# A change to a kernel

A Trainium2 kernel in raw Bass. Each change is traced through the code before it is run; then its result is given, and at the end why.

## The inputs

From the reference program:

~~~python
kernel_name = 'mk_recurrent_d1_jaxref_r8_c84225'
_drawn_inputs = setup_inputs
def setup_inputs(seed: int=0):
    np.random.seed(seed)
    _w = jnp.asarray
    def _L0_attn_setup():
        import jax, jax.numpy as jnp
        import numpy as np
        H = 16
        EPS = 1e-12
        def _l2norm(t):
            n = jnp.sqrt(jnp.sum(t * t, axis=-1, keepdims=True))
            return t / jnp.maximum(n, EPS)
        key = jax.random.key(seed)
        ks = jax.random.split(key, 7)
        B, L, D = (2, 256, 128)
        s = 0.02
        return {'x': jax.random.normal(ks[0], (B, L, D), dtype=jnp.float32), 'Wq': jax.random.normal(ks[1], (D, D), dtype=jnp.float32) * s, 'Wk': jax.random.normal(ks[2], (D, D), dtype=jnp.float32) * s, 'Wv': jax.random.normal(ks[3], (D, D), dtype=jnp.float32) * s, 'Wo': jax.random.normal(ks[4], (D, D), dtype=jnp.float32) * s, 'Wb': jax.random.normal(ks[5], (D, H), dtype=jnp.float32) * s, 'bb': jnp.zeros((H,), dtype=jnp.float32)}
    _L0_attn_in = _L0_attn_setup()
    def _L0_ffn_setup():
        import jax, jax.numpy as jnp
        import numpy as np
        B, S, D, F, E = (8, 128, 128, 512, 8)
        EPS = 1e-05
        key = jax.random.key(seed)
        ks = jax.random.split(key, 4)
        s = 0.02
        return {'input_features': jax.random.normal(ks[0], (B, S, D), jnp.float32), 'centroids': jax.random.normal(ks[1], (E, D), jnp.float32) * 0.1, 'ln_g': jnp.ones((E, D), jnp.float32), 'ln_b': jnp.zeros((E, D), jnp.float32), 'w1': jax.random.normal(ks[2], (E, D, F), jnp.float32) * s, 'b1': jnp.zeros((E, F), jnp.float32), 'w2': jax.random.normal(ks[3], (E, F, D), jnp.float32) * s, 'b2': jnp.zeros((E, D), jnp.float32)}
    _L0_ffn_in = _L0_ffn_setup()
    _d = {'L0_attn_x': _L0_attn_in['x'], 'L0_attn_Wq': _L0_attn_in['Wq'], 'L0_attn_Wk': _L0_attn_in['Wk'], 'L0_attn_Wv': _L0_attn_in['Wv'], 'L0_attn_Wo': _L0_attn_in['Wo'], 'L0_attn_Wb': _L0_attn_in['Wb'], 'L0_attn_bb': _L0_attn_in['bb'], 'L0_ffn_centroids': _L0_ffn_in['centroids'], 'L0_ffn_ln_g': _L0_ffn_in['ln_g'], 'L0_ffn_ln_b': _L0_ffn_in['ln_b'], 'L0_ffn_w1': _L0_ffn_in['w1'], 'L0_ffn_b1': _L0_ffn_in['b1'], 'L0_ffn_w2': _L0_ffn_in['w2'], 'L0_ffn_b2': _L0_ffn_in['b2']}
    _x0 = _d['L0_attn_x']
    _d['L0_attn_x'] = jax.random.normal(jax.random.fold_in(jax.random.key(seed), 1), (8, 512, 128), dtype=_x0.dtype)
    del _x0
    return _d
def setup_inputs(seed=0):
    import zlib
    import numpy as np
    out = dict(_drawn_inputs(seed))
    spreads = {'L0_attn_bb': (0.0, 0.746),
     'L0_ffn_ln_g': (1.0, 0.6),
     'L0_ffn_ln_b': (0.0, 0.8),
     'L0_ffn_b1': (0.0, 0.8),
     'L0_ffn_b2': (0.0, 0.586)}
    factors = {'L0_attn_Wb': 5.661, 'L0_ffn_centroids': 3.4, 'L0_ffn_w1': 6.354, 'L0_ffn_w2': 4.988}
    for name, (base, spread) in spreads.items():
        noise = np.random.default_rng([zlib.crc32(name.encode()), seed]).standard_normal(out[name].shape)
        drawn = base * np.exp(spread * noise) if base else spread * noise
        out[name] = jnp.asarray(drawn.astype(out[name].dtype))
    for name, factor in factors.items():
        out[name] = (out[name] * factor).astype(out[name].dtype)
    return out
~~~

## The kernel

This version passes the check below. Parts that the changes do not touch are left out, as marked.

~~~python
from contextlib import ExitStack
import concourse.bass as bass
from concourse import mybir
F32 = mybir.dt.float32
BF16 = mybir.dt.bfloat16
I32 = mybir.dt.int32
ALU = mybir.AluOpType
ACT = mybir.ActivationFunctionType
AX = mybir.AxisListType
P = 128
D = 128
H, DH = 16, 8
SEQS, SEQ = 8, 512
NT = SEQS * SEQ // P
TPS = SEQ // P
E, F = 8, 512
FC = F // P
TOKENS = NT * P
SLOTS = NT + E - 1
LEAD = 3
ALL = SLOTS + LEAD
KVW = DH * H * DH
BANK = 512
CQ, CK, CV, CB, CA = 0, D, 2 * D, 3 * D, 3 * D + H
PW = CA + E
RX, RALPHA, RSC1, RSH1, RSC2, RSH2, RS = 0, D, D + 1, D + 2, D + 3, D + 4, D + 5
HALF_ROW = RS
RW = 2 * HALF_ROW
LN_EPS = 1e-5
NORM_EPS2 = 1e-24
NOWHERE = 8192.0
RB = 3
RG = 12
EARLY = 6
FIRST = 3
def build(nc, x, wq, wk, wv, wo, wb, bb, cent, ln_g, ln_b, w1, b1, w2, b2, out):
    rows_dram = nc.dram_tensor("token_rows", (TOKENS, RW), F32).ap()
    first_dram = nc.dram_tensor("token_rows_first_units", (TOKENS, HALF_ROW), F32).ap()
    xt = x.rearrange("s (j p) d -> p (s j) d", p=P)
    out_rows = out.rearrange("s l d -> (s l) d")
    ctx = ExitStack()
    with ctx:
        def sb(name, shape, dt=F32):
            return ctx.enter_context(nc.sbuf_tensor(name, shape, dt))
        def sem(name):
            return ctx.enter_context(nc.semaphore(name))
        row = sb("row", [P, NT, RW])
        proj = sb("proj", [P, NT, PW])
        wcat = sb("wcat", [D, PW])
        wo_sb = sb("wo_sb", [D, D])
        small = sb("small", [(3 + FC) * E, D])
        gb = sb("gb", [D, 2 * E])
        bb_bc = sb("bb_bc", [P, H])
        w1_sb = sb("w1_sb", [D, E, F])
        w2_sb = sb("w2_sb", [P, E, FC, D])
        b1_sb = sb("b1_sb", [P, E, FC])
        b2_sb = sb("b2_sb", [1, E, D])
        w1s = [sb(f"w1s{i}", [D, F]) for i in range(2)]
        ones_row = sb("ones_row", [1, P])
        col = sb("col", [P, D])
        colhead = sb("colhead", [P, H, DH])
        pidx = sb("pidx", [P, 1])
        pidx_i = sb("pidx_i", [P, 1], I32)
        phead_i = sb("phead_i", [P, 1], I32)
        phead = sb("phead", [P, 1])
        pplus = sb("pplus", [P, 1])
        rev = sb("rev", [P, E])
        steps = sb("steps", [P, NT])
        tileno = sb("tileno", [P, NT])
        slotno = sb("slotno", [P, ALL])
        ident = sb("ident", [P, P])
        tri = sb("tri", [P, P])
        before = sb("before", [P, P], BF16)
        ones = sb("ones", [P, P], BF16)
        same_head = sb("same_head", [P, P])
        st1 = sb("st1", [P, NT, 6])
        st2 = sb("st2", [P, NT, 6])
        mean1 = sb("mean1", [P, NT])
        var1 = sb("var1", [P, NT])
        mean2 = sb("mean2", [P, NT])
        var2 = sb("var2", [P, NT])
        tmp = sb("tmp", [P, NT])
        kv = sb("kv", [P, 2, KVW])
        xs = [sb("xs", [P, TPS, D]), kv[:, 0, 0:TPS * D].rearrange("p (j c) -> p j c", j=TPS)]
        qk = xs[0][:, :, :].rearrange("p (i a) c -> p i (a c)", i=2)
        xT = sb("xT", [D, 2, P])
        m = sb("m", [P, KVW])
        sq = [z.rearrange("p (j c) -> p j c", j=TPS) for z in (m[:, :], kv[:, 1, :])]
        ss = sb("ss", [P, NT, 2, H])
        rnorm = sb("rnorm", [P, NT, 2, H])
        mx = sb("mx", [P, NT])
        mw = sb("mw", [P, NT])
        oh_all = sb("oh", [P, NT + 1, E], BF16)
        oh = oh_all[:, 0:NT, :]
        pe8 = [sb(f"pe8{i}", [P, 4 + E]) for i in range(2)]
        pos = sb("pos", [P, NT])
        pos_i = sb("pos_i", [P, NT], I32)
        pa_i = sb("pa_i", [P, NT], I32)
        pb_i = sb("pb_i", [P, NT], I32)
        pa = sb("pa", [P, NT])
        pb = sb("pb", [P, NT])
        inv = sb("inv", [P, 2, ALL])
        nothing = sb("nothing", [P, ALL])
        tok = sb("tok", [P, ALL])
        past = sb("past", [P, ALL])
        gidx = sb("gidx", [P, ALL], I32)
        uidx = sb("uidx", [P, EARLY], I32)
        sidx = sb("sidx", [P, ALL], I32)
        scmp = sb("scmp", [1, ALL, E - 1])
        sexp = sb("sexp", [1, ALL])
        sexp_i = sb("sexp_i", [1, ALL], I32)
        WORK = max(RB * (F + 5 * D), NT * (3 * H + 2 * E + P // 2 + 3 * ALL // 2))
        work = sb("work", [P, WORK])
        used = [0]
        def part(words):
            used[0] += words
            assert used[0] <= WORK
            return work[:, used[0] - words:used[0]]
        logit = part(NT * H).rearrange("p (n h) -> p n h", n=NT)
        tmp_n = part(NT * 2 * H).rearrange("p (n a h) -> p n a h", n=NT, a=2)
        eq = part(NT * E).rearrange("p (n e) -> p n e", n=NT)
        cmp = part(NT * E).rearrange("p (e n) -> p e n", e=E)
        ohb = part(NT * P // 2).bitcast(BF16).rearrange("p (n c) -> p n c", n=NT)
        oha = part(NT * 3 * ALL // 2).bitcast(BF16).rearrange("p (a n s) -> p a n s", n=NT, a=3)
        apart = tmp_n[:, 0:P // (2 * H), :, :].rearrange("p n a h -> p (n a h)")
        attn = sb("attn", [P, 2, D])
        state = sb("state", [P, TPS - 1, D])
        qT = sb("qT", [P, 2, P])
        aT = xT
        rg = proj
        used[0] = 0
        xl, xlT, y, sg, o = (part(RB * D).rearrange("p (r c) -> p r c", r=RB) for _ in range(5))
        hT = part(RB * F).rearrange("p (r c t) -> p r c t", r=RB, c=FC)
        xn = proj[:, RG:2 * RG, 0:D]
        u = kv[:, 0, 0:RB * D].rearrange("p (r c) -> p r c", r=RB)
        bank = ctx.enter_context(nc.psum_tensor("bank", [P, 8, BANK], F32))
        prefix = bank[:, 0:4, :].rearrange("p (i a) c -> p i (a c)", i=2)
        small_ps = bank[:, 6, 0:(3 + FC) * E]
        ranks_ps = bank[:, 6, 0:(NT + 1) * E]
        rank_ps, total_ps = ranks_ps[:, 0:NT * E], ranks_ps[:, NT * E:]
        inv_ps = bank[:, 7, 0:2 * ALL]
        st_ps = bank[:, 4, 0:D]
        qT_ps = bank[:, 5, 0:P]
        aT_ps = bank[:, 6, 0:P]
        s_ps = bank[:, 7, 0:D]
        hT_ps = [bank[:, i, :] for i in (0, 1)]
        xlT_ps = bank[:, 5, 0:P]
        y_ps = [bank[:, i, 0:D] for i in (6, 7)]
        names = """w_in small_in bb_in wo_in ffn_in iota_ok const_ok small_T small_ok dv
            st1_ok var1_ok sqrt1_ok scale1_ok xs_ok xs_act_ok st2_ok xT_ps_ok xT_ok pj_ps_ok pj_ok sq_ok
            sum_ok ss_ok ln2_ok logit_ok lnk_ok lnq_ok r2_ok sig_ok mx_ok alpha_ok pl bvs_ok q_scale_ok scalars_ok
            oh_ok rank_ok digits_ok valid_ok oneh_ok apart_ok ohb_ok inv_ok inv_read idx_ok
            bv_ok qn_ok kv_ok pre_ok m_ok red_ok qk_ok qT_ps_ok qT_ok st_ps_ok st_ok aT_ps_ok aT_ok s_ps_ok s_ok rows_x_out rows_out
            xn_ok xl_ok xlT_ps_ok xlT_ok w1_ok hT_ps_ok b1_ok hT_ok y_ps_ok z_ok u_ok sg_ok y2_ok o_ok o_free"""
        S = {n: sem(n) for n in names.split()}
        (w_in, small_in, bb_in, wo_in, ffn_in, iota_ok, const_ok, small_T, small_ok, dv,
         st1_ok, var1_ok, sqrt1_ok, scale1_ok, xs_ok, xs_act_ok, st2_ok, xT_ps_ok, xT_ok, pj_ps_ok, pj_ok, sq_ok,
         sum_ok, ss_ok, ln2_ok, logit_ok, lnk_ok, lnq_ok, r2_ok, sig_ok, mx_ok, alpha_ok, pl, bvs_ok, q_scale_ok, scalars_ok,
         oh_ok, rank_ok, digits_ok, valid_ok, oneh_ok, apart_ok, ohb_ok, inv_ok, inv_read, idx_ok,
         bv_ok, qn_ok, kv_ok, pre_ok, m_ok, red_ok, qk_ok, qT_ps_ok, qT_ok, st_ps_ok, st_ok, aT_ps_ok, aT_ok, s_ps_ok,
         s_ok, rows_x_out, rows_out,
         xn_ok, xl_ok, xlT_ps_ok, xlT_ok, w1_ok, hT_ps_ok, b1_ok, hT_ok, y_ps_ok, z_ok, u_ok, sg_ok, y2_ok,
         o_ok, o_free) = S.values()
        x_in = [sem(f"x_in{i}") for i in range(SEQS // 2)]
        gath = [sem(f"gath{i}") for i in range(RG)]
        scat = [sem(f"scat{i}") for i in range(RB)]
        def real(s):
            return not isinstance(s, int) or 0 <= s < SLOTS
        def ahead(eng, *values):
            return [v if isinstance(v, int) else eng.snap(v) for v in values]
        def slot_steps(eng, step, keep, ahead_by):
            known = {}
            def expert_of(s, k):
                if k not in known:
                    at = sexp_i[0:1, s:s + 1] if isinstance(s, int) else sexp_i[0:1, bass.ds(s, 1)]
                    known[k] = eng.value_load(at, min_val=0, max_val=E - 1)
                return known[k]
            for s in range(FIRST):
                step(s, s, 0, expert_of)
            carried = {k: eng.alloc_register(f"expert_{k}") for k in range(FIRST - keep, FIRST + ahead_by)}
            for k, reg in carried.items():
                eng.reg_mov(reg, expert_of(k, k))
            with eng.Fori(0, (SLOTS - FIRST) // RG) as it:
                known.clear()
                for k, reg in carried.items():
                    known[k] = eng.snap(reg, min_val=0, max_val=E - 1)
                for k in range(FIRST, FIRST + RG):
                    step(it * RG + k, k, it, expert_of)
                for k, reg in carried.items():
                    eng.reg_mov(reg, expert_of(it * RG + k + RG, k + RG))
            known.clear()
            for k, reg in carried.items():
                known[SLOTS - FIRST + k] = eng.snap(reg, min_val=0, max_val=E - 1)
            for s in range(SLOTS, SLOTS + FIRST):
                step(s, s, 0, expert_of)
        halves = slice(0, NT // 2), slice(NT // 2, NT)
        block = ctx.enter_context(nc.Block())
        @block.sync
        def _(sp):
            for i in range(SEQS // 2):
                two = slice(i * 2 * TPS, (i + 1) * 2 * TPS)
                sp.dma_start(row[:, two, RX:RX + D], xt[:, two, :]).then_inc(x_in[i], 16)
            sp.dma_start(bb_bc[:, :], bb.partition_broadcast(P)).then_inc(bb_in, 16)
            sp.wait_ge(w_in, 64)
            sp.dma_start(wo_sb[:, :], wo).then_inc(wo_in, 16)
            sp.dma_start(w1_sb[:, :, :], w1.rearrange("e d f -> d e f")).then_inc(ffn_in, 16)
            sp.dma_start(w2_sb[:, :, :, :], w2.rearrange("e (c p) d -> p e c d", p=P)).then_inc(ffn_in, 16)
            sp.dma_start(b2_sb[:, :, :], b2.unsqueeze(0)).then_inc(ffn_in, 16)
            sp.wait_ge(alpha_ok, 1)
            sp.wait_ge(scalars_ok, 1)
            sp.dma_start(first_dram.rearrange("(n p) c -> p n c", p=P), row[:, :, 0:RS]).then_inc(rows_x_out, 16)
            with sp.Fori(0, SEQS) as b:
                sp.wait_ge(s_ok, b * TPS + TPS)
                sp.dma_start(rows_dram[bass.ds(b * SEQ, SEQ), :].rearrange("(j p) c -> p j c", p=P),
                             row[:, bass.ds(b * TPS, TPS), :]).then_inc(rows_out, 16)
        @block.gpsimd
        def _(pool):
            g = nc.gpsimd
            def iota(ap, pattern, base=0, per_partition=0):
                return g.iota(ap, pattern, base=base, channel_multiplier=per_partition, allow_small_or_imprecise_dtypes=True)
            iota(pidx_i[:, :], [[0, 1]], per_partition=1)
            iota(col[:, :], [[1, D]])
            iota(pidx[:, :], [[0, 1]], per_partition=1)
            iota(pplus[:, :], [[0, 1]], base=1, per_partition=1)
            iota(colhead[:, :, :], [[1, H], [0, DH]])
            iota(rev[:, :], [[-1, E]], base=E)
            iota(steps[:, :], [[P, NT]])
            iota(tileno[:, :], [[1, NT]])
            iota(slotno[:, :], [[1, ALL]]).then_inc(iota_ok, 1)
            def squares(b, i, width):
                pool.wait_ge(pj_ok, b * TPS + TPS + TPS)
                pool.wait_ge(sum_ok, b + 1)
                p4 = proj[:, bass.ds(b * TPS, TPS), CQ:CQ + width]
                g.tensor_tensor(sq[i][:, :, 0:width], p4, p4, ALU.mult).then_inc(sq_ok, 1)
            with pool.Fori(0, SEQS // 2 - 1) as pair:
                for i in range(2):
                    squares(pair * 2 + i, i, 2 * D)
            squares(SEQS - 2, 0, 2 * D)
            squares(SEQS - 1, 1, D)
            pool.wait_ge(lnq_ok, 2)
            a_q, r_q, t_q = ss[:, :, 0, :], rnorm[:, :, 0, :], tmp_n[:, :, 0, :]
            g.tensor_tensor(t_q, r_q, r_q, ALU.mult).then_inc(pl, 1)
            pool.wait_ge(pl, 1)
            g.tensor_tensor(t_q, t_q, a_q, ALU.mult).then_inc(pl, 1)
            pool.wait_ge(pl, 2)
            g.tensor_scalar(t_q, t_q, -0.5, 1.5, ALU.mult, ALU.add).then_inc(pl, 1)
            pool.wait_ge(pl, 3)
            g.tensor_tensor(r_q, r_q, t_q, ALU.mult).then_inc(q_scale_ok, 1)
            pool.wait_ge(q_scale_ok, 1)
            def scale_values(b):
                v4 = proj[:, bass.ds(b * TPS, TPS), CV:CV + D].rearrange("p j (h e) -> p j h e", e=DH)
                g.tensor_tensor(v4, v4, rnorm[:, bass.ds(b * TPS, TPS), 1, :].unsqueeze(3).to_broadcast([P, TPS, H, DH]),
                                ALU.mult).then_inc(bv_ok, 1)
            def norm_queries(b):
                q4 = proj[:, bass.ds(b * TPS, TPS), CQ:CQ + D].rearrange("p j (h d) -> p j h d", d=DH)
                g.tensor_tensor(q4, q4, rnorm[:, bass.ds(b * TPS, TPS), 0, :].unsqueeze(3).to_broadcast([P, TPS, H, DH]),
                                ALU.mult).then_inc(qn_ok, 1)
# ... lines 258 to 276 left out
            scale_values(0)
            outer_products(0, True)
            with pool.Fori(1, SEQS - 1) as b:
                outer_products(b, True)
            outer_products(SEQS - 1, False)
            pool.wait_ge(rows_x_out, 16)
# ... lines 283 to 285 left out
            def gather(s, to, source, index):
                g.indirect_dma_start(rg[:, s % RG, to], None, source[:, :],
                                     bass.IndirectOffsetOnAxis(ap=index[:, s:s + 1], axis=0)).then_inc(gath[s % RG], 16)
            def write(s):
                if s >= 2:
                    pool.wait_ge(scat[(s - 2) % RB], 16 * ((s - 2) // RB) + 16)
                    pool.sem_inc(o_free, 1)
                pool.wait_ge(o_ok, s + 1)
                g.indirect_dma_start(out_rows[:, :], bass.IndirectOffsetOnAxis(ap=sidx[:, s:s + 1], axis=0),
                                     o[:, s % RB, :], None, bounds_check=TOKENS - 1,
                                     oob_is_err=False).then_inc(scat[s % RB], 16)
# ... lines 297 to 315 left out
        def _(act):
# ... lines 317 to 330 left out
            def rough_scale_1(i):
                n = halves[i]
                act.wait_ge(var1_ok, i + 1)
                a.activation(tmp[:, n], var1[:, n], ACT.Ln).then_inc(sqrt1_ok, 1)
                act.wait_ge(sqrt1_ok, 2 * i + 1)
                a.activation(row[:, n, RSC1], tmp[:, n], ACT.Exp, scale=-0.5).then_inc(sqrt1_ok, 1)
# ... lines 337 to 339 left out
            def xn_of(b, i, j):
                r = row[:, bass.ds(b * TPS + j, 1), :].rearrange("p o c -> p (o c)")
                a.activation(xs[i][:, j, :], r[:, RX:RX + D], ACT.Identity, bias=r[:, RSH1:RSH1 + 1],
                             scale=r[:, RSC1:RSC1 + 1]).then_inc(xs_act_ok, 1)
            def out_xT(c, j):
                act.wait_ge(xT_ps_ok, c)
                a.copy(xT[:, j % 2, :], bank[:, 4 + j % 2, 0:P]).then_inc(xT_ok, 1)
            def sequence(b, i, more_xn, more_xT):
                n = b * TPS
                c = ahead(act, *(n + j + 1 for j in range(TPS + 1)))
                if more_xn:
                    before_b = ahead(act, b)[0]
                for j in range(TPS):
                    if j < TPS - 1 or more_xT:
                        out_xT(c[j + 1], j + 1)
                    if j in (0, 1) and more_xn:
                        if j == 0:
                            act.wait_ge(st2_ok, before_b)
                        xn_of(b + 1, 1 - i, 2 + j)
                    act.wait_ge(pj_ps_ok, c[j])
                    a.copy(proj[:, bass.ds(n + j, 1), :], bank[:, j:j + 1, 0:PW]).then_inc(pj_ok, 1)
                    if j == 1 and isinstance(b, int) and b == 0:
                        rough_scale_1(1)
# ... lines 363 to 365 left out
            out_xT(1, 0)
            sequence(0, 0, False, True)
            act.wait_ge(scale1_ok, 2)
            with act.Fori(0, (SEQS - 2) // 2) as pair:
                for i in (1, 0):
                    sequence(pair * 2 + 2 - i, i, True, True)
            sequence(SEQS - 1, 1, False, False)
            act.wait_ge(ln2_ok, 1)
            a.activation(tmp[:, :], var2[:, :], ACT.Ln).then_inc(r2_ok, 1)
            act.wait_ge(r2_ok, 1)
            a.activation(row[:, :, RSC2], tmp[:, :], ACT.Exp, scale=-0.5).then_inc(r2_ok, 1)
            for i, done in ((1, lnk_ok), (0, lnq_ok)):
                act.wait_ge(ss_ok, 2 - i)
                a.activation(tmp_n[:, :, i, :], ss[:, :, i, :], ACT.Ln).then_inc(done, 1)
                act.wait_ge(done, 1)
                a.activation(rnorm[:, :, i, :], tmp_n[:, :, i, :], ACT.Exp, scale=-0.5).then_inc(done, 1)
            act.wait_ge(logit_ok, 1)
            a.activation(logit, logit, ACT.Sigmoid).then_inc(sig_ok, 1)
            act.wait_ge(mx_ok, 1)
            a.activation(row[:, :, RALPHA], mx[:, :], ACT.Sigmoid).then_inc(alpha_ok, 1)
            act.wait_ge(xT_ps_ok, NT)
            def out_s(n, c, r):
                act.wait_ge(s_ps_ok, c)
                a.copy(row[:, bass.ds(n, 1), RS:RS + D], s_ps.unsqueeze(1)).then_inc(s_ok, 1)
            def out_aT(c, r):
                act.wait_ge(aT_ps_ok, c)
                a.copy(aT[:, r, :], aT_ps).then_inc(aT_ok, 1)
            def stage(n, j):
                a.copy(qk[:, j % 2:j % 2 + 1, :], proj[:, bass.ds(n, 1), CQ:CQ + 2 * D]).then_inc(qk_ok, 1)
            def partition_one_hot(n):
                if not isinstance(n, int) or n:
                    act.wait_ge(ohb_ok, n)
                a.activation(apart, col[:, :], ACT.Square, bias=pb[:, bass.ds(n, 1)], scale=-1.0).then_inc(apart_ok, 1)
                act.wait_ge(apart_ok, n + 1)
                a.activation(ohb[:, bass.ds(n, 1), :].rearrange("p o c -> p (o c)"), apart, ACT.Relu, bias=1.0,
                             scale=-1.0).then_inc(ohb_ok, 1)
            def tiles(b, first, last):
                at = range(0 if first else -1, TPS)
                c = dict(zip(at, ahead(act, *(b * TPS + j for j in at))))
                g = ahead(act, *(b * (TPS - 1) + j for j in range(TPS)))
                for j in range(TPS):
                    n = b * TPS + j
                    if j:
                        act.wait_ge(qT_ps_ok, g[j])
                        a.copy(qT[:, j % 2, :], qT_ps).then_inc(qT_ok, 1)
                    if j >= 2 or not first:
                        out_s(n - 2, c[j - 1], j % 2)
                    if j >= 1 or not first:
                        out_aT(c[j], (j - 1) % 2)
                    if j == 0 and first:
                        act.wait_ge(st_ps_ok, 1)
                    if j < 2 or not last:
                        if j == 2:
                            act.wait_ge(qn_ok, b + 2)
                        stage(n + 2, j)
                    if j == 1 and first:
                        act.wait_ge(valid_ok, 1)
                        a.activation(oha[:, 2, :, :], oha[:, 0, :, :], ACT.Copy, scale=pplus[:, 0:1]).then_inc(oneh_ok, 1)
                    if first and j >= 2:
                        partition_one_hot(j - 2)
                    elif not first and not last:
                        at = 2 + (b - 1) * (TPS + 1) + j + (j > 2)
                        partition_one_hot(at)
                        if j == 2:
                            partition_one_hot(at + 1)
            act.wait_ge(qn_ok, 1)
            stage(0, 0)
            stage(1, 1)
            tiles(0, True, False)
            with act.Fori(1, SEQS - 1) as b:
                tiles(b, False, False)
            tiles(SEQS - 1, False, True)
            out_s(NT - 2, NT - 1, 0)
            out_aT(NT, (NT - 1) % 2)
            out_s(NT - 1, NT, 1)
            act.wait_ge(idx_ok, 1)
            def layernorm_1(s, k, rounds):
                r, n = k % RG, rounds + k // RG
                split = r < EARLY and not (isinstance(n, int) and n == 0)
                act.wait_ge(gath[r], n * 16 + 16 + (16 if split else 0))
                rows = rg[:, r, :]
                a.activation(xn[:, r, :], rows[:, RX:RX + D], ACT.Identity, bias=rows[:, RSH1:RSH1 + 1],
                             scale=rows[:, RSC1:RSC1 + 1]).then_inc(xn_ok, 1)
            def layernorm_2(s, k):
                act.wait_ge(xn_ok, s + 1)
                rows = rg[:, k % RG, :]
                a.activation(xl[:, k % RB, :], xn[:, k % RG, :], ACT.Identity, bias=rows[:, RSH2:RSH2 + 1],
                             scale=rows[:, RSC2:RSC2 + 1]).then_inc(xl_ok, 1)
            def gain_and_shift(s, k, e):
                act.wait_ge(xlT_ps_ok, s + 1)
                a.activation(xlT[:, k % RB, :], xlT_ps, ACT.Identity, bias=gb[:, bass.ds(e + E, 1)],
                             scale=gb[:, bass.ds(e, 1)]).then_inc(xlT_ok, 1)
            for s in range(3):
                layernorm_1(s, s, 0)
                if s < 2:
                    layernorm_2(s, s)
            gain_and_shift(0, 0, act.value_load(sexp_i[0:1, 0:1], min_val=0, max_val=E - 1))
            def step(s, k, rounds, expert_of):
                if real(s - 1):
                    act.wait_ge(b1_ok, s)
                    a.activation(hT[:, (k - 1) % RB, :, :], hT[:, (k - 1) % RB, :, :], ACT.Relu).then_inc(hT_ok, 1)
                if real(s):
                    layernorm_2(s + 2, k + 2)
                if real(s - 2):
                    act.wait_ge(z_ok, s - 1)
                    a.activation(sg[:, (k - 2) % RB, :], y[:, (k - 2) % RB, :], ACT.Sigmoid).then_inc(sg_ok, 1)
                if real(s):
                    gain_and_shift(s + 1, k + 1, expert_of(s + 1, k + 1))
                    expert_of(s + 2, k + 2)
                    layernorm_1(s + 3, k + 3, rounds)
            slot_steps(act, step, 0, 2)
        @block.tensor
        def _(pe):
            t = nc.tensor
            pe.wait_ge(const_ok, 1)
            pe.wait_ge(small_in, 64)
            t.transpose(small_ps, small[:, :], ident[0:(3 + FC) * E, 0:(3 + FC) * E]).then_inc(small_T, 1)
            pe.wait_ge(small_ok, 1)
            pe.wait_ge(w_in, 64)
            def turn_xn(i, j):
                t.transpose(bank[:, 4 + j % 2, 0:P], xs[i][:, j, :], ident[:, :]).then_inc(xT_ps_ok, 1)
            def sequence(b, i, more):
                n = b * TPS
                c = ahead(pe, *(n + j + 1 for j in range(TPS)))
                a2, a3, s2 = ahead(pe, 2 * b + 1, 2 * b + 2, b + 2)
                for j in range(TPS):
                    if j == 1:
                        pe.wait_ge(xs_act_ok, a2)
                    if j == 2:
                        pe.wait_ge(xs_act_ok, a3)
                    if j < TPS - 1:
                        turn_xn(i, j + 1)
                    elif more:
                        pe.wait_ge(xs_ok, s2)
                        turn_xn(1 - i, 0)
                    pe.wait_ge(xT_ok, c[j])
                    pe.wait_ge(pj_ok, c[j])
                    t.matmul(bank[:, j, 0:PW], xT[:, j % 2, :], wcat[:, :], start=True, stop=True).then_inc(pj_ps_ok, 1)
            pe.wait_ge(xs_ok, 1)
            turn_xn(0, 0)
            with pe.Fori(0, SEQS // 2 - 1) as pair:
                for i in range(2):
                    sequence(pair * 2 + i, i, True)
            sequence(SEQS - 2, 0, True)
            sequence(SEQS - 1, 1, False)
            pe.wait_ge(oh_ok, 1)
            oh2 = oh_all[:, :, :].rearrange("p n e -> p (n e)")
            t.matmul(ranks_ps, before[:, :], oh2, start=True, stop=False)
            for back in range(1, NT + 1):
                last = t.matmul(ranks_ps[:, back * E:], ones[:, :], oh2[:, 0:(NT + 1 - back) * E], start=False,
                                stop=(back == NT))
            last.then_inc(rank_ok, 1)
            pe.wait_ge(wo_in, 16)
            def turn_output(j, c, g):
                pe.wait_ge(red_ok, c[j + 1])
                if not isinstance(c[j], int) or c[j] > 1:
                    pe.wait_ge(aT_ok, c[j - 1])
                if j % TPS == 0:
                    t.transpose(aT_ps, attn[:, j % 2, :], ident[:, :]).then_inc(aT_ps_ok, 1)
                else:
                    t.matmul(aT_ps, attn[:, j % 2, :], ident[:, :], start=True, stop=False)
                    pe.wait_ge(qT_ok, g[j])
                    pe.wait_ge(st_ok, g[j])
                    t.matmul(aT_ps, state[:, j % TPS - 1, :], qT[:, j % 2, :], start=False, stop=True).then_inc(aT_ps_ok, 1)
            def output_product(j, c):
                pe.wait_ge(aT_ok, c[j])
                if not isinstance(c[j], int) or c[j] > 1:
                    pe.wait_ge(s_ok, c[j - 1])
                t.matmul(s_ps, aT[:, j % 2, :], wo_sb[:, :], start=True, stop=True).then_inc(s_ps_ok, 1)
            def tiles(b, first, last):
                at = range(-2, TPS + 1) if first else range(-3, TPS + 1)
                c = dict(zip(at, ahead(pe, *(b * TPS + j + 1 for j in at))))
                g = {j: s for j, s in zip(range(TPS), ahead(pe, *(b * (TPS - 1) + j for j in range(TPS))))}
                g[-1] = g[0]
                for j in range(TPS):
                    def sums(half):
                        return t.matmul(prefix[:, j % 2, half * BANK:(half + 1) * BANK], tri[:, :],
                                        kv[:, j % 2, half * BANK:(half + 1) * BANK], start=True, stop=True)
                    pe.wait_ge(kv_ok, c[j])
                    if j >= 2 or not first:
                        pe.wait_ge(m_ok, c[j - 2])
                    sums(0)
                    pe.wait_ge(qk_ok, c[j])
                    if j:
                        if j > 1 or not first:
                            pe.wait_ge(qT_ok, g[j - 1])
                        t.transpose(qT_ps, qk[:, j % 2, 0:D], ident[:, :]).then_inc(qT_ps_ok, 1)
                    sums(1).then_inc(pre_ok, 1)
                    if j < TPS - 1:
                        if j or not first:
                            pe.wait_ge(st_ok, g[j])
                        t.matmul(st_ps, qk[:, j % 2, D:2 * D],
                                 proj[:, bass.ds(b * TPS + j, 1), CV:CV + D].rearrange("p o c -> p (o c)"), start=(j == 0),
                                 stop=True, skip_group_check=True).then_inc(st_ps_ok, 1)
                    if j == 0 and last:
                        pe.wait_ge(inv_read, 1)
                    if j >= 2 or not first:
                        output_product(j - 2, c)
                    if j or not first:
                        turn_output(j - 1, c, g)
            tiles(0, True, False)
            with pe.Fori(1, SEQS - 1) as b:
                tiles(b, False, False)
            pe.wait_ge(oneh_ok, 2)
            pe.wait_ge(ohb_ok, NT)
            pe.wait_ge(s_ok, (SEQS - 1) * TPS - 2)
            for n in range(NT):
                last = t.matmul(inv_ps, ohb[:, n, :], oha[:, 1:3, n, :], start=(n == 0), stop=(n == NT - 1))
            last.then_inc(inv_ok, 1)
            tiles(SEQS - 1, False, True)
            c = {j: (SEQS - 1) * TPS + j + 1 for j in range(TPS + 1)}
            g = {j: (SEQS - 1) * (TPS - 1) + j for j in range(TPS)}
            turn_output(TPS - 1, c, g)
            output_product(TPS - 2, c)
            output_product(TPS - 1, c)
            pe.wait_ge(ffn_in, 48)
            def transpose_x(s, k):
                pe.wait_ge(xl_ok, s + 1)
                t.transpose(xlT_ps, xl[:, k % RB, :], ident[:, :]).then_inc(xlT_ps_ok, 1)
            transpose_x(0, 0)
            def step(s, k, rounds, expert_of):
                if real(s):
                    pe.wait_ge(xlT_ok, s + 1)
                    pe.wait_ge(w1_ok, s + 1)
                    for c in range(FC):
                        last = t.matmul(hT_ps[k % 2][:, c * P:(c + 1) * P], w1s[k % 2][:, c * P:(c + 1) * P],
                                        xlT[:, k % RB, :], start=True, stop=True)
                    last.then_inc(hT_ps_ok, 1)
                    transpose_x(s + 1, k + 1)
                if real(s - 1):
                    e = expert_of(s - 1, k - 1)
                    if real(s - 3):
                        pe.wait_ge(z_ok, s - 2)
                    t.matmul(y_ps[(k - 1) % 2], ones_row[:, :], b2_sb[:, bass.ds(e, 1), :].rearrange("p o d -> p (o d)"),
                             start=True, stop=False)
                    pe.wait_ge(hT_ok, s)
                    for c in range(FC):
                        last = t.matmul(y_ps[(k - 1) % 2], hT[:, (k - 1) % RB, c, :],
                                        w2_sb[:, bass.ds(e, 1), c, :].rearrange("p o d -> p (o d)"),
                                        start=False, stop=(c == FC - 1))
                    last.then_inc(y_ps_ok, 1)
                if real(s):
                    expert_of(s, k)
            slot_steps(pe, step, 1, 0)
        @block.vector
        def _(dve):
            v = nc.vector
            chain = [0]
            def link(ins, meanwhile=None):
                chain[0] += 1
                ins.then_inc(dv, 1)
                if meanwhile:
                    meanwhile()
                dve.wait_ge(dv, chain[0])
            dve.wait_ge(iota_ok, 1)
            v.memset(ones[:, :], 1.0)
            v.memset(ones_row[:, :], 1.0)
            v.memset(row[:, :, RS + D:RW], 0.0)
            v.memset(oh_all[:, NT, :], 0.0)
            for z in pe8:
                v.memset(z[:, :], 0.0)
            link(v.tensor_single_scalar(phead_i[:, :], pidx_i[:, :], 3, ALU.arith_shift_right))
            v.tensor_scalar(tri[:, :], col[:, :], pidx[:, 0:1], None, ALU.is_ge)
            v.tensor_scalar(before[:, :], col[:, :], pidx[:, 0:1], None, ALU.is_gt)
            v.tensor_scalar(ident[:, :], col[:, :], pidx[:, 0:1], None, ALU.is_equal).then_inc(const_ok, 1)
            link(v.tensor_copy(phead[:, :], phead_i[:, :]))
            v.tensor_scalar(same_head[:, :], colhead[:, :, :].rearrange("p h d -> p (h d)"), phead[:, 0:1], None, ALU.is_equal)
            dve.sem_inc(sum_ok, 2)
            def mean_and_variance(st, mean, var, tmp, meanwhile=None):
                v.tensor_tensor(mean, st[:, :, 1], st[:, :, 4], ALU.add)
                v.tensor_tensor(tmp, st[:, :, 1], st[:, :, 4], ALU.subtract)
                link(v.tensor_tensor(var, st[:, :, 2], st[:, :, 5], ALU.add), meanwhile)
                v.tensor_scalar(mean, mean, 0.5, None, ALU.mult)
                v.scalar_tensor_tensor(tmp, tmp, 0.25, tmp, ALU.mult, ALU.mult)
                link(v.tensor_scalar(var, var, 1.0 / D, LN_EPS, ALU.mult, ALU.add), meanwhile)
                return v.tensor_tensor(var, var, tmp, ALU.add)
            def newton(r, a_, t_, meanwhile=None):
                link(v.tensor_tensor(t_, r, r, ALU.mult), meanwhile)
                link(v.scalar_tensor_tensor(t_, t_, -0.5, a_, ALU.mult, ALU.mult), meanwhile)
                return v.scalar_tensor_tensor(r, t_, 1.5, r, ALU.add, ALU.mult)
            taken = [0]
            def statistics_of_x():
                n = taken[0]
                taken[0] += 1
                if n % (2 * TPS) == 0:
                    dve.wait_ge(x_in[n // (2 * TPS)], 16)
                return v.bn_stats(st1[:, n, :], row[:, n, RX:RX + D])
            def scale_1(i, meanwhile=None):
                n = halves[i]
                mean_and_variance(st1[:, n, :], mean1[:, n], var1[:, n], tmp[:, n], meanwhile).then_inc(var1_ok, 1)
                if meanwhile:
                    meanwhile()
                    meanwhile()
                dve.wait_ge(sqrt1_ok, 2 * i + 2)
                link(newton(row[:, n, RSC1], var1[:, n], tmp[:, n], meanwhile), meanwhile)
                v.scalar_tensor_tensor(row[:, n, RSH1], mean1[:, n], -1.0, row[:, n, RSC1], ALU.mult,
                                       ALU.mult).then_inc(scale1_ok, 1)
                dve.wait_ge(scale1_ok, i + 1)
            for _ in range(NT // 2):
                last = statistics_of_x()
            link(last)
            scale_1(0, statistics_of_x)
            def xn_of(b, i):
                for j in range(2):
                    r = row[:, bass.ds(b * TPS + j, 1), :].rearrange("p o c -> p (o c)")
                    last = v.tensor_scalar(xs[i][:, j, :], r[:, RX:RX + D], r[:, RSC1:RSC1 + 1], r[:, RSH1:RSH1 + 1],
                                           ALU.mult, ALU.add)
                last.then_inc(xs_ok, 1)
            def statistics(b, i, count, count_act):
                dve.wait_ge(xs_ok, count)
                for j in range(TPS):
                    if j == 2:
                        dve.wait_ge(xs_act_ok, count_act)
                    last = v.bn_stats(st2[:, bass.ds(b * TPS + j, 1), :].rearrange("p o c -> p (o c)"), xs[i][:, j, :])
                last.then_inc(st2_ok, 1)
            def squared_norms(b, i, count):
                dve.wait_ge(sq_ok, count)
                v.tensor_reduce(ss[:, bass.ds(b * TPS, TPS), :, :].rearrange("p j a h -> p j (a h)"),
                                sq[i].rearrange("p j (h d) -> p j h d", d=DH), AX.X, ALU.add).then_inc(sum_ok, 1)
            xn_of(0, 0)
            xn_of(1, 1)
            while taken[0] < NT:
                last = statistics_of_x()
            link(last)
            scale_1(1)
            for b in range(2):
                statistics(b, b, b + 1, 2 * b + 2)
            with dve.Fori(0, (SEQS - 2) // 2) as pair:
                for i in range(2):
                    b = pair * 2 + 2 + i
                    turned, b0, b1, a1 = ahead(dve, (b - 1) * TPS, b - 1, b + 1, b * 2 + 2)
                    dve.wait_ge(xT_ps_ok, turned)
                    dve.wait_ge(st2_ok, b0)
                    xn_of(b, i)
                    statistics(b, i, b1, a1)
                    squared_norms(b - 2, i, b0)
            dve.wait_ge(st2_ok, SEQS)
            mean_and_variance(st2, mean2[:, :], var2[:, :], tmp[:, :]).then_inc(ln2_ok, 1)
            def clamp(part):
                return v.tensor_scalar(part, part, NORM_EPS2, None, ALU.max)
            done = (SEQS - 2) * TPS
            dve.wait_ge(sum_ok, SEQS)
            clamp(ss[:, 0:done, :, :].rearrange("p n a h -> p (n a h)"))
            squared_norms(SEQS - 2, 0, SEQS - 1)
            dve.wait_ge(pj_ok, NT + TPS)
            k4 = proj[:, NT - TPS:NT, CK:CK + D]
            link(v.tensor_tensor(sq[1][:, :, D:2 * D], k4, k4, ALU.mult))
            def last_sums(half):
                link(v.tensor_reduce(ss[:, NT - TPS:NT, half, :],
                                     sq[1][:, :, half * D:(half + 1) * D].rearrange("p j (h d) -> p j h d", d=DH), AX.X, ALU.add))
                clamp(ss[:, done:NT, half, :]).then_inc(ss_ok, 1)
            dve.wait_ge(sum_ok, SEQS + 1)
            last_sums(1)
# ... lines 719 to 724 left out
            def over_tiles(ap):
                return ap.unsqueeze(1).to_broadcast([P, NT, E])
            def over_experts(ap):
                return ap.unsqueeze(2).to_broadcast([P, NT, E])
# ... lines 729 to 764 left out
            def slot_experts():
                link(v.tensor_tensor(scmp[:, :, :], slotno[0:1, :].unsqueeze(2).to_broadcast([1, ALL, E - 1]),
                                     pe8[es][0:1, 4:4 + E - 1].unsqueeze(1).to_broadcast([1, ALL, E - 1]), ALU.is_ge))
                link(v.tensor_reduce(sexp[:, :], scmp[:, :, :], AX.X, ALU.add))
                v.tensor_copy(sexp_i[:, :], sexp[:, :])
# ... lines 770 to 810 left out
            def take_w1(s, k, e):
                v.tensor_copy(w1s[k % 2][:, :], w1_sb[:, bass.ds(e, 1), :].rearrange("p o f -> p (o f)")).then_inc(w1_ok, 1)
            take_w1(0, 0, dve.value_load(sexp_i[0:1, 0:1], min_val=0, max_val=E - 1))
            def step(s, k, rounds, expert_of):
                done, r, ga = real(s - 2), (k - 2) % RB, (k - 2) % RG
                if real(s):
                    expert_of(s + 1, k + 1)
                if done:
                    dve.wait_ge(y_ps_ok, s - 1)
                    v.scalar_tensor_tensor(y[:, r, :], y_ps[(k - 2) % 2], rg[:, ga, RALPHA:RALPHA + 1], xn[:, ga, :],
                                           ALU.mult, ALU.add).then_inc(z_ok, 1)
                if real(s):
                    take_w1(s + 1, k + 1, expert_of(s + 1, k + 1))
                if done:
                    dve.wait_ge(z_ok, s - 1)
                    if ga < EARLY:
                        dve.wait_ge(gath[ga], (rounds + (k - 2) // RG) * 16 + 32)
                    v.tensor_tensor(u[:, r, :], y[:, r, :], rg[:, ga, RS:RS + D], ALU.mult).then_inc(u_ok, 1)
                if real(s):
                    e = expert_of(s, k)
                    dve.wait_ge(hT_ps_ok, s + 1)
                    v.tensor_tensor(hT[:, k % RB, :, :], hT_ps[k % 2].rearrange("p (c t) -> p c t", c=FC),
                                    b1_sb[:, bass.ds(e, 1), :].rearrange("p o c -> p (o c)").unsqueeze(2).to_broadcast([P, FC, P]),
                                    ALU.add).then_inc(b1_ok, 1)
                    expert_of(s + 2, k + 2)
                if done:
                    dve.wait_ge(sg_ok, s - 1)
                    dve.wait_ge(u_ok, s - 1)
                    v.tensor_tensor(u[:, r, :], u[:, r, :], sg[:, r, :], ALU.mult).then_inc(y2_ok, 1)
                    dve.wait_ge(y2_ok, s - 1)
                    dve.wait_ge(o_free, s - 1)
                    v.tensor_tensor(o[:, r, :], u[:, r, :], rg[:, ga, RX:RX + D], ALU.add).then_inc(o_ok, 1)
            slot_steps(dve, step, 0, 2)
_INS = ["L0_attn_x", "L0_attn_Wq", "L0_attn_Wk", "L0_attn_Wv", "L0_attn_Wo", "L0_attn_Wb", "L0_attn_bb",
        "L0_ffn_centroids", "L0_ffn_ln_g", "L0_ffn_ln_b", "L0_ffn_w1", "L0_ffn_b1", "L0_ffn_w2", "L0_ffn_b2"]
def kernel(**inputs):
# ... lines 847 to 851 left out
    for name in _INS:
        a = _np.ascontiguousarray(inputs[name])
        arrays[f"in_{name}"] = a
        args.append(nc.dram_tensor(f"in_{name}", a.shape, mybir.dt.from_np(a.dtype), kind="ExternalInput").ap())
    args.append(nc.dram_tensor("out_dram", (SEQS, SEQ, D), F32, kind="ExternalOutput").ap())
# ... lines 857 to 860 left out
~~~

## The check

Each version is built for the chip and then run in the instruction-level simulator with its race detector on. The run must end, and the outputs must be finite and agree with the reference within bounds. A version can fail by a data race, a semaphore race, a deadlock, NaN or inf, wrong values, a read of memory that it has not written, or a refusal by the build. The simulator fills memory that was never written with NaN and refuses most reads of bytes that still belong to an earlier tile.

## Change 1, to the kernel above

~~~diff
--- before.py
+++ after.py
@@ -135,6 +135,7 @@
         u = kv[:, 0, 0:RB * D].rearrange("p (r c) -> p r c", r=RB)
         bank = ctx.enter_context(nc.psum_tensor("bank", [P, 8, BANK], F32))
         prefix = bank[:, 0:4, :].rearrange("p (i a) c -> p i (a c)", i=2)
+        spare_ps = bank[:, 7, 0:P]
         small_ps = bank[:, 6, 0:(3 + FC) * E]
         ranks_ps = bank[:, 6, 0:(NT + 1) * E]
         rank_ps, total_ps = ranks_ps[:, 0:NT * E], ranks_ps[:, NT * E:]
@@ -477,9 +478,14 @@
         @block.tensor
         def _(pe):
             t = nc.tensor
+            def stay_awake(products):
+                for _ in range(products):
+                    t.matmul(spare_ps, ident[:, :], ident[:, :], start=True, stop=True)
             pe.wait_ge(const_ok, 1)
+            stay_awake(8)
             pe.wait_ge(small_in, 64)
             t.transpose(small_ps, small[:, :], ident[0:(3 + FC) * E, 0:(3 + FC) * E]).then_inc(small_T, 1)
+            stay_awake(12)
             pe.wait_ge(small_ok, 1)
             pe.wait_ge(w_in, 64)
             def turn_xn(i, j):
@@ -508,6 +514,7 @@
                     sequence(pair * 2 + i, i, True)
             sequence(SEQS - 2, 0, True)
             sequence(SEQS - 1, 1, False)
+            stay_awake(24)
             pe.wait_ge(oh_ok, 1)
             oh2 = oh_all[:, :, :].rearrange("p n e -> p (n e)")
             t.matmul(ranks_ps, before[:, :], oh2, start=True, stop=False)
@@ -515,6 +522,7 @@
                 last = t.matmul(ranks_ps[:, back * E:], ones[:, :], oh2[:, 0:(NT + 1 - back) * E], start=False,
                                 stop=(back == NT))
             last.then_inc(rank_ok, 1)
+            stay_awake(14)
             pe.wait_ge(wo_in, 16)
             def turn_output(j, c, g):
                 pe.wait_ge(red_ok, c[j + 1])
@@ -578,11 +586,13 @@
             turn_output(TPS - 1, c, g)
             output_product(TPS - 2, c)
             output_product(TPS - 1, c)
+            stay_awake(8)
             pe.wait_ge(ffn_in, 48)
             def transpose_x(s, k):
                 pe.wait_ge(xl_ok, s + 1)
                 t.transpose(xlT_ps, xl[:, k % RB, :], ident[:, :]).then_inc(xlT_ps_ok, 1)
             transpose_x(0, 0)
+            stay_awake(4)
             def step(s, k, rounds, expert_of):
                 if real(s):
                     pe.wait_ge(xlT_ok, s + 1)
@@ -591,6 +601,7 @@
                         last = t.matmul(hT_ps[k % 2][:, c * P:(c + 1) * P], w1s[k % 2][:, c * P:(c + 1) * P],
                                         xlT[:, k % RB, :], start=True, stop=True)
                     last.then_inc(hT_ps_ok, 1)
+                    expert_of(s, k)
                     transpose_x(s + 1, k + 1)
                 if real(s - 1):
                     e = expert_of(s - 1, k - 1)
@@ -604,8 +615,6 @@
                                         w2_sb[:, bass.ds(e, 1), c, :].rearrange("p o d -> p (o d)"),
                                         start=False, stop=(c == FC - 1))
                     last.then_inc(y_ps_ok, 1)
-                if real(s):
-                    expert_of(s, k)
             slot_steps(pe, step, 1, 0)
         @block.vector
         def _(dve):
~~~

### Trace

1. The hunks in order.
 - `spare_ps = bank[:, 7, 0:P]`: a name for bank 7, columns 0 to 127, all partitions.
 - `stay_awake(products)`: plain matmuls of `ident` by `ident` into `spare_ps`, with no wait and no increment.
 - Calls: 8 after `const_ok`; 12 after the `small_T` transpose; 24 before `oh_ok`; 14 after `rank_ok`; 8 after the last `output_product`; 4 after `transpose_x(0, 0)`.
 - `expert_of(s, k)` on PE moves from the end of `step` to just after `hT_ps_ok`.

2. Operands. `ident` is a [128, 128] F32 SBUF tile, and the output is 128 fp32 columns, 512 bytes within a 2 KiB bank. `t.matmul(s_ps, aT..., wo_sb...)` has the same shape and dtypes. The vector engine writes `ident` in the instruction that increments `const_ok`, and the first call follows `pe.wait_ge(const_ok, 1)`. The operand is legal and written before its first read.

3. Who else uses bank 7? Printed names are `inv_ps` (columns 0 to 2*ALL-1; NT=32, SLOTS=39, ALL=42, so 84 columns), `s_ps` (columns 0 to 127) and `y_ps[1]` (columns 0 to 127). Every one overlaps `spare_ps`, so each call needs its neighbours checked.

4. Calls of 8 and 12 at the start. `small_ps` is in bank 6; (3+4)*8 = 56 columns. The engine that evacuates it touches bank 6 while PE writes bank 7. `s_ps` and `inv_ps` have not been used yet. Projections then use banks 0 to 3, and `xT` turns use 4 and 5. No overlap appears.

5. Calls of 24 and 14. Before `oh_ok`, bank 7 still has no reader. `ranks_ps` is in bank 6, 33*8 = 264 columns, and its accumulation chain is not interrupted, since the 14 come after `last`. Does the later zero-region clear matter? The first `output_product` is itself `start=True` on the same engine, and the Trainium skill's TensorE page says matmuls start and complete in program order. These two calls are closed by that order.

6. The 8 after the last product. The lines now read `output_product(TPS - 1, c)` and then `stay_awake(8)`, with `pe.wait_ge(ffn_in, 48)` only afterwards. With j=3, `c[3]` = 7*4+3+1 = 32. The product waits `aT_ok` >= 32 and `s_ok` >= `c[2]` = 31, writes `s_ps`, and increments `s_ps_ok` to 32.

7. The reader of that result is ScalarE: `out_s(NT - 1, NT, 1)` waits `s_ps_ok` >= 32, then runs `a.copy(row[:, bass.ds(n, 1), RS:RS + D], s_ps.unsqueeze(1)).then_inc(s_ok, 1)`, which takes `s_ok` to 32. Does PE wait for `s_ok` >= 32 before the spare products? Its last such wait is for 31, which covers tile 30 only. `s_ps_ok` = 32 lets the copy start, and nothing holds the first spare matmul, which writes the same 128 columns of bank 7 on the same partitions. The write and the read are unordered.

8. Could some earlier wait order it indirectly? `aT_ok` = 32 comes from `out_aT(NT, ...)`, which ScalarE issues before `out_s(NT - 1, NT, 1)`, so it says nothing of the later copy. `ffn_in` is a DMA semaphore and stands after the spare products. In the code before the change, the next PE wait of consequence was `xl_ok` >= 1 in `transpose_x(0, 0)`, which ScalarE increments after that copy; the first write to `y_ps[1]` came later still. The new products stand ahead of that wait.

9. Consequence: the PSUM page makes a TensorE write against a ScalarE read of one bank and quadrant a collision, whichever bytes are touched. If the spare product lands first, tile 31's columns `RS:RS+D` of `row` would also be the identity, a wrong value behind the race.

10. The 4 after `transpose_x(0, 0)`. That transpose waits `xl_ok` >= 1, behind the last copy on ScalarE. `y_ps[1]` is first written at the step with k=2, later on PE. This call closes.

11. The moved `expert_of`. At s=0, PE has waited `xlT_ok` and `w1_ok`; VectorE loads `sexp_i` itself before `take_w1`, so the bytes exist. At k=1, `known[0]` is used; in the loop at k=3, `known[2]` comes from the carried register, and k=14 is known when `reg_mov` runs. At the tail, s=39 uses `known[38]` from the register. Indices are unchanged.

12. Weighing: the only fault found is the unordered pair in steps 6 to 8, present on any schedule because no semaphore joins the two. A race detector is expected to report bank 7, spare product against the last `out_s` copy, ahead of any comparison of values.

Verdict before the run: it fails with a data race (chance of passing: 4 in 100).

### Result

The version failed with a data race.

~~~text
PsumBankConflict: PSUM bank conflict (core 0): Activation READ(bank) and the earlier PE WRITE(bank) both use PSUM bank 7, partitions 0-31, and nothing orders them: the earlier instruction is PE instruction #396 and engine Activation is only synchronized with PE instructions through #388.
Prior Instruction I-2326 :  PE Matmult out=[dt.float32@bank_set+3584:[[4096, 128], [1, 128]]] in=[dt.float32@ident_set:[[128, 128], [1, 128]], dt.float32@ident_set:[[128, 128], [1, 128]]] start_tensor_calc=True stop_tensor_calc=True tile_size=(128, 128) tile_position=(0, 0) 
Current Instruction I-1232 : ACT TensorCopy wait:S[s_ps_ok]>=32 out=[dt.float32@row_set+8379:[[8512, 128], [1, 128]]] in=[dt.float32@bank_set+3584:[[4096, 128], [1, 128]]]  update:S[s_ok]++1
~~~

## Trying a fix

Steps 6 to 8 found this fault. PE #396 writes `ident` by `ident` into bank 7 in `stay_awake(8)`; I-1232 is the `out_s` copy waiting `s_ps_ok` >= 32, ordered only after PE #388. PE must wait for that copy's `s_ok` increment.

~~~diff
--- before.py
+++ after.py
@@ -587,4 +587,5 @@
             output_product(TPS - 2, c)
             output_product(TPS - 1, c)
+            pe.wait_ge(s_ok, NT)
             stay_awake(8)
             pe.wait_ge(ffn_in, 48)
~~~

`s_ok` rises once per tile, so 32 means that the last copy out of bank 7 is complete before the first spare product. That copy needs only products PE issued before the new wait, so no cycle forms and the count is reachable. The other spare calls have no open reader of bank 7, and the moved `expert_of` keeps its indices. A small risk remains in the registers or the build. Chance of passing: 93 in 100.

The patched version passed the check.

The pass confirms that the new wait removes the reported conflict, with all six calls on bank 7 and the moved `expert_of` in place; neither was tested alone, and the patched version was not run on a chip. The patch cures the fault. It gives up only the overlap of the eight spare products after the last `output_product` with the last `out_s` copy. The forecast's clearance of the other spare calls leans in part on left-out lines. No other printed place needs mending.

## Why change 1 failed

The rule is in the message (same bank, nothing orders the pair) and in the Trainium skill's PSUM page: TensorE and ScalarE must be kept apart by bank and quadrant. Before the change, the `xl_ok` wait in `transpose_x(0, 0)` protected the copy, because ScalarE raises `xl_ok` after it and PE's next write to bank 7 came later still.

A chip could be harmed: by that page, a TensorE write at the same time as a ScalarE read in one bank and quadrant raises `PSUM_COLLISION`, and a spare product landing first would leave the identity in place of the last result (not run).

The trace in hindsight. The forecast was right, and by the real cause. Steps 6 to 8 decided it, and they hold: PE's wait covered the copy of tile 30 but not that of tile 31, and `aT_ok`, `ffn_in` and `xl_ok` were ruled out as ordering. The message settles the doubt over indirect ordering: nothing orders the pair, and ACT is synchronized with PE only through #388. It reports this one conflict, so it does not by itself clear the other calls; the patched version keeps all six on bank 7 and passes. Steps 6 to 8 rest on printed lines alone; steps 4, 5 and 11 lean in part on left-out ones, such as the reader of `small_ps`, the other users of bank 7 and the call that fills `sexp_i`.

To carry over. When filler matmuls are added on PE into a PSUM bank that other code uses, find the last read or write of that bank and quadrant by another engine and the PE wait that covers that very access, not the one a tile earlier. A semaphore that PE itself raised releases the reader and does not hold PE back.
